# A change to a kernel

A Trainium2 kernel in raw Bass. Each change is traced through the code before it is run; then its result is given, and at the end why.

## The inputs

From the reference program:

~~~python
kernel_name = 'mk_flamingo_gated_d1_seqx_r4_c88f54'
~~~

The reference program's inputs, by name, type and shape:

~~~text
x: float32 [32, 112, 256]
ctx_1024: float32 [32, 375, 256]
g_xattn: float32 [1]
g_ffn: float32 [1]
L0_xattn_Wq: float32 [256, 256]
L0_xattn_bq: float32 [256]
L0_xattn_Wk: float32 [256, 256]
L0_xattn_bk: float32 [256]
L0_xattn_Wv: float32 [256, 256]
L0_xattn_bv: float32 [256]
L0_xattn_Wo: float32 [256, 256]
L0_xattn_bo: float32 [256]
L0_xattn_w1: float32 [64, 3]
L0_xattn_b1: float32 [64]
L0_xattn_w2: float32 [64, 64]
L0_xattn_b2: float32 [64]
L0_xattn_w3: float32 [1, 64]
L0_xattn_b3: float32 [1]
L0_ffn_w_gate: float32 [1024, 256]
L0_ffn_w_up: float32 [1024, 256]
L0_ffn_w_down: float32 [256, 1024]
~~~

## The kernel

This version passes the check below. Parts that the changes do not touch are left out, as marked.

~~~python
import math
from contextlib import ExitStack
import concourse.bass as bass
from concourse import mybir
F32 = mybir.dt.float32
BF16 = mybir.dt.bfloat16
ALU = mybir.AluOpType
ACT = mybir.ActivationFunctionType
AX = mybir.AxisListType
B, SQ, SK, D = 32, 112, 375, 256
H, DK = 16, 16
P = 128
C = D // P
HG = P // DK
KC = 3
KR = P
KEYS = [min(KR, SK - c * KR) for c in range(KC)]
SKP = KC * KR
VW = 32
F = 1024
FC = F // P
DH = 64
LOG_T_MIN, LOG_T_MAX = math.log(0.1), math.log(10.0)
EPS = 1e-5
ROUND = 1.5 * 2.0 ** 23
FLT_MAX = 3.4028234663852886e38
TWO_ONES = 1.0 + 0x3F80 / 2.0 ** 23
PARTS = 3
K_STACK = [0, 1, 2, 0, 1, 0]
STACK = len(K_STACK) * DK
MROW = STACK
SLOTS = 8
RING = 4
KRING = 6
CRING = 6
VRING = 3
SRING = 8
K_AHEAD = 2
Q_AHEAD = 2
V_LAG = 2
BACK = 26
O_LAG = 4
P_LAG = 5
LN_GROUPS = [(0, 1), (1, 4), (4, 10)]
HOMED = 4
LN2 = math.log(2.0)
TILES = B * SQ // P
GROUP = 2
EARLY_TILES = 22
EARLY_GROUPS = EARLY_TILES // GROUP
TAILED = EARLY_GROUPS + 1
HRING, XRING, T_LAG, Y_LAG, YRING = 4, 8, 2, 5, 4
ON_DVE = 7
XSC_MIN = 1e-5 * math.sqrt(EPS)
GROUPS = TILES // GROUP
TAIL = SLOTS * B + 2
def gated_block(nc, x_d, ctx_d, cst, out_d):
    qbounce = nc.dram_tensor("qbounce", (KRING, PARTS, DK * H, SQ), BF16).ap()
    x2_d = nc.dram_tensor("x2_dram", (B, SQ, D), F32).ap()
# ... lines 60 to 62 left out
    with es:
        def sb(name, shape, dt=F32):
            return es.enter_context(nc.sbuf_tensor(name, shape, dt))
        def ps(name, shape, dt=F32):
            return es.enter_context(nc.psum_tensor(name, shape, dt))
        def sem(name):
            return es.enter_context(nc.semaphore(name))
        wq, wk, wv, wo = (sb(f"w{n}_sb", [P, C, D]) for n in "qkvo")
        bq, bk = sb("bq_sb", [P, C]), sb("bk_sb", [P, C])
        bv, bo = sb("bv_sb", [P, D]), sb("bo_sb", [P, D])
        w1b = sb("w1b_sb", [P, 3, DH])
        w2t, w3b = sb("w2t_sb", [DH, DH]), sb("w3b_sb", [DH, P])
        b1, b2, b3 = sb("b1_sb", [DH, 1]), sb("b2_sb", [DH, 1]), sb("b3_sb", [P, 1])
        gx, tg, ln2 = sb("gx_sb", [P, 1]), sb("tg_sb", [P, 1]), sb("ln2_sb", [P, 1])
        ident, identb = sb("ident_sb", [P, P]), sb("identb_sb", [P, P], BF16)
        hmask = sb("hmask_sb", [P, HG])
        st1, mv = sb("st1", [SQ, B, 6]), sb("mv", [SQ, B, 2])
        rstd, vpe, sdev = sb("rstd", [SQ, B]), sb("vpe", [P, B]), sb("sdev", [P, B])
        ctxt = sb("ctxt", [P, CRING, C, SK])
        xn, xnt = sb("xn", [SQ, D]), sb("xnt", [P, C, SQ])
# ... lines 83 to 92 left out
        nmp, nmr, nmt = sb("nmp", [SQ, PARTS, H], BF16), sb("nmr", [SQ, H]), sb("nmt", [PARTS * H, SQ], BF16)
        ex = sb("ex", [P, 4, SK])
        stats = sb("stats", [SQ, RING, H, 6])
        fa, fb, fc, fd, fe = (sb(f"f{i}", [SQ, 2 * H]) for i in "abcde")
        prod, prodm = sb("prod", [P, 2, C]), sb("prodm", [P, 2, HG, C])
        hid1, hid2 = sb("hid1", [DH, 2 * H]), sb("hid2", [DH, 2 * H])
        lt, ltc = sb("lt", [P, 2 * H]), sb("ltc", [P, 2 * H])
        ct = sb("ct", [P, RING, H])
        pt = sb("pt", [P, 8, KC, SQ])
        oa = sb("oa", [P, H // 4, SQ])
        rl, on, onn, ong = sb("rl", [SQ, H]), sb("on", [SQ, D]), sb("onn", [SQ, D]), sb("ong", [SQ, D])
        ot = sb("ot", [P, C, SQ])
        xa, xm, x2 = sb("xa", [SQ, 2, D]), sb("xm", [SQ, 2, D]), sb("x2", [SQ, 2, D])
        xt = sb("xt", [P, 2, D])
        LN_REST = LN_GROUPS[-1][1]
        PAIRS = (B - LN_REST) // 2
        x_in_pt = pt[0:SQ, :, :, :].rearrange("s a c q -> s (a c q)")
        passing = [x2[:, :, :], xt[0:SQ, :, :], xm[:, :, :]]
        def x_row(b):
            return x_in_pt[:, b * D:(b + 1) * D]
        FW = D * F // P
# ... lines 114 to 131 left out
        def roomy(ring, elements, bf16=False):
            first = room_at[0]
            each = elements // 2 if bf16 else elements
            room_at[0] = first + ring * each
            view = room.ap().bitcast(BF16) if bf16 else room.ap()
            scale = 2 if bf16 else 1
            return [view[:, scale * (first + i * each):scale * (first + (i + 1) * each)] for i in range(ring)]
# ... lines 139 to 141 left out
        def in_half(h):
            return slice(h * FW // 2, (h + 1) * FW // 2)
        def halves(n):
            return [slice(0, F // 2), slice(F // 2, F)] if n == TILES - 1 else [slice(0, F)]
        def need(k):
            return (P * k + P - 1) // SQ
        def xqt(k):
            slot = k % (GROUP * TAILED)
            home, at = (in_kp, slot) if slot < 17 else (in_kf, slot - 17) if slot < EARLY_TILES else (in_ctx, slot - EARLY_TILES)
            return home[:, at * D:(at + 1) * D].rearrange("p (c r) -> p c r", c=C)
# ... lines 152 to 155 left out
        RIDE, RIDE_H, RIDE_G = SK, H // 4 * SQ, H // 4 * SQ + 2 * H
# ... lines 157 to 161 left out
        t_h3 = p_o[:, RIDE_H:RIDE_H + 2 * H]
        OT_AT = 2
        V_AT = {6: (0, V_LAG), 7: (1, V_LAG), 0: (2, V_LAG + 1)}
        V_COPY_AT = {7: (0, V_LAG), 0: (1, V_LAG + 1), 1: (2, V_LAG + 1)}
# ... lines 166 to 170 left out
        def st_home(r, i):
            return p_s[1][:, i, :] if r + BACK >= TAIL and r % 2 == 1 else p_t[i][:, :]
        def ride_of(t, m5):
            return last_ride if m5 == B - 1 else tail_ride if t >= TAIL else ride[t % 2]
        def p_xq(i):
            home = p_s[0].ap().bitcast(BF16).rearrange("p b k -> p (b k)") if i < EARLY_GROUPS else p_t[1].ap().bitcast(BF16)
            return home[:, 0:GROUP * D].rearrange("p (g c r) -> p g c r", g=GROUP, c=C)
# ... lines 178 to 188 left out
        s_prp, s_pra = sem("s_setup_pool"), sem("s_setup_act")
# ... lines 190 to 193 left out
        s_kst = [sem(f"s_kstack{i}") for i in range(KRING)]
        s_qst = [sem(f"s_qstack{i}") for i in range(KRING)]
        s_qd = sem("s_q_in_dram")
        s_s, s_max, s_e1, s_bn = sem("s_scores"), sem("s_max"), sem("s_exp1"), sem("s_bn")
        s_mp, s_mpx, s_mt, s_mtc, s_mrow = sem("s_m_split"), sem("s_m_chain"), sem("s_m_transposed"), sem("s_m_copied"), sem("s_m_rows")
        s_feat, s_fx, s_fr = sem("s_feats"), sem("s_feat_chain"), sem("s_feat_recip")
        s_h1, s_g1, s_h2, s_g2, s_h3, s_lt, s_ltx, s_c = (sem(f"s_mlp_{i}") for i in ("h1", "g1", "h2", "g2", "h3", "logt", "clip", "c"))
        s_st, s_e2, s_pv, s_oc = sem("s_scores_t"), sem("s_exp2"), sem("s_pv"), sem("s_o_copied")
        s_ob, s_rl, s_on, s_onx, s_ong = (sem(f"s_o_{i}") for i in ("back", "recip", "normed", "guard_chain", "guarded"))
        s_ott, s_otc, s_op, s_xb, s_x2 = sem("s_ot"), sem("s_ot_copied"), sem("s_o_projected"), sem("s_xb"), sem("s_x2")
        s_wl = [sem(f"s_f_weights{i}") for i in range(3)]
        s_gfl, s_abs, s_tot, s_tn, s_scl, s_fw = (sem(f"s_f_{i}") for i in (
            "gate_loaded", "abs_sums", "total", "totals_chain", "scaled", "levels"))
        s_xl2 = [sem(f"s_f_stat_tile{i}") for i in range(2)]
        s_sc0, s_raw, s_raw2, s_smallw = sem("s_f_scaled_by_pool"), sem("s_f_unclipped"), sem("s_f_unclipped_by_pool"), sem("s_setup_weights")
# ... lines 209 to 214 left out
        s_ht = [sem(f"s_f_ht{i}") for i in range(HRING)]
        s_hd = sem("s_f_last_clip")
        s_y, s_ysc, s_yc, s_yo = (sem(f"s_f_{i}") for i in ("down", "yscale", "y_scaled", "y"))
        s_xr = [sem(f"s_f_residual{i}") for i in range(XRING)]
        s_out = [sem(f"s_f_out{i}") for i in range(YRING)]
        WEIGHTS = 11
        PRP_ONES, PRP_ROWS, PRP_LN2, PRP_VA = 1, 3, 4, 4 + VRING
        WQ, IDB, TGBO, W1B = 2, 3, 1, 4
        WRAW_AT, ABS_AT, TOT_AT, VA_AT = (6, 1, 3), ((13, 14), (9, 10), (11, 12)), 15, (20, 25, 26)
        SCALE_AT, UNCLIPPED_AT, CLIP_ROWS = ((17, 19), (16, 17), (20, 21)), ((25, 26), (18, 19), (24, 24)), 6
        PAIR_AT, PAIR_BN, PAIR_AGGR, ROWS_AT = 2, 10, 11, 9
        TN_TOT, TN_SCALE, TN_TGD = 2, 3, 4
        LN_DONE = 4 * len(LN_GROUPS)
        LN_VPE, LN_ALL = LN_DONE + 1, LN_DONE + 2
        LN_AT, LN_SQRT_AT, LN_RSTD_AT = (None, -16, -6), (None, -13, -4), (None, None, -4)
        FIRST_STACK, X2_AT = -10, -8
        REST_VAR, REST_SQRT, REST_RSTD = 6 * SLOTS + 6, 6 * SLOTS + 7, 7 * SLOTS + 1
        def ln_group(x):
            return next(i for i, (first, end) in enumerate(LN_GROUPS) if first <= x < end)
        def pair_at(t, lag):
            j, off = divmod(t - PAIR_AT - lag, 3)
            return j if off == 0 and 0 <= j < PAIRS else None
        def count(per_batch, n, extra=0):
            return per_batch * n + extra
        def ring_count(per_use, n, ring):
            return per_use * (n // ring + 1)
        ORDER = ["V2", "Q", "K0", "OP", "K1", "OB", "V0", "V1"]
        OF = {"Q": Q_AHEAD, "V0": -V_LAG, "V1": -V_LAG, "V2": -V_LAG - 1, "OP": -P_LAG, "K0": K_AHEAD, "K1": K_AHEAD, "OB": -O_LAG}
        FIRST, FIRST_KEYS = 2, {-16: (0, 0), -14: (0, 1), -12: (1, 0), -10: (1, 1)}
        def k_home(f, c):
            return p_t[c] if f < FIRST else p_m
        def active(piece, n):
            return 0 <= n + OF[piece] < B
        def emptied(piece, n):
            b = n + OF[piece]
            return {
                "Q": (s_qc, count(1, b, 1)),
                "V0": (s_vc, count(3, b, 1)), "V1": (s_vc, count(3, b, 2)), "V2": (s_vc, count(3, b, 3)),
                "K0": (s_kc, count(2, b, 1)), "K1": (s_kc, count(2, b, 2)),
                "OB": (s_on, count(1, b, 1)), "OP": (s_x2, count(1, b, 1)),
            }[piece]
        def before(piece, n):
            at = ORDER.index(piece)
            while n >= -K_AHEAD:
                at -= 1
                if at < 0:
                    n, at = n - 1, SLOTS - 1
                if n >= -K_AHEAD and active(ORDER[at], n) and not (ORDER[at] in ("K0", "K1") and n + K_AHEAD < FIRST):
                    return emptied(ORDER[at], n)
            return None
        def exps_done(t, i):
            return 2 * t + i + 1
        def pair_of(n):
            return n % 2 == 0 and 2 <= n <= B
        def roomy_row(n):
            return pair_of(n) and n < B
        def queries_at(n):
            return 0 if roomy_row(n - 1) else 1
        def turned(t):
            n, p = divmod(t, SLOTS)
            x = n + 1 + Q_AHEAD if p == 7 and pair_of(n) else n + Q_AHEAD if p == 0 and not pair_of(n - 1) else B
            return x if 0 <= x < B else None
        BETWEEN = {SLOTS * (B + 3) + 4: 0, SLOTS * (B + 3) + 6: 1, SLOTS * (B + 3) + 7: 2, SLOTS * (B + 4) + 1: 3, SLOTS * (B + 4) + 2: 4, SLOTS * (B + 4) + 5: 5, SLOTS * (B + 5) + 4: 6, SLOTS * (B + 6) + 4: 7}
        X_AT, SQ_AT = TAIL, 9
        VAR_AT, SQRT_AT, RSTD_AT, RSTD_LATE = SLOTS * B + 6, SLOTS * B + 7, SLOTS * (B + 3) + 2, 18
        IDLE = {TILES: 2, TILES + 3: 1}
        LATE_AT = {10: TAILED, 13: TAILED + 1}
        def stat_slot(b):
            n = b + P_LAG + 2
            return SLOTS * n + 5 if n > B - 2 else SLOTS * (n + n % 2) + 7
        def stat_load_slot(b):
            return SLOTS * (b + P_LAG + 1) + 6 if b + P_LAG + 2 > B - 2 else SLOTS * (b + P_LAG + 2)
        def group_at(t, lag):
            i, odd = divmod(t - X_AT - lag, 2)
            return i if odd == 0 and 0 <= i < TAILED else None
        def timeline(slot, tile):
            for t in range(-SLOTS * K_AHEAD, SLOTS * (B + P_LAG + 1) + 7):
                slot(t)
                if t in BETWEEN:
                    tile(BETWEEN[t])
            for s in range(len(BETWEEN), TILES + Y_LAG + 3):
                tile(s)
        block = es.enter_context(nc.Block())
        @block.sync
        def _(sp):
            def load_ctx(b):
                sp.dma_start(ctxt[:, b % CRING], ctx_d[b].rearrange("(c p) k -> p c k", p=P)).then_inc(s_ctx[b % CRING], 16)
            def load_xa(b):
                sp.dma_start(xa[:, b % 2, :], x_d[b]).then_inc(s_xa[b % 2], 16)
            def load_w(dst, name, done):
                sp.dma_start(dst[:, :, :], cst[name].rearrange("(c p) o -> p c o", p=P)).then_inc(done, 16)
            def load_x(i):
                first, end = LN_GROUPS[i]
                sp.dma_start(x_in_pt[:, first * D:end * D].rearrange("s (b d) -> s b d", d=D), x_d[first:end].rearrange("b s d -> s b d")).then_inc(s_xs[i], 16)
# ... lines 309 to 315 left out
            def load_pair(j):
                if j >= len(passing):
                    sp.wait_ge(s_pbn, count(1, j - len(passing), 1))
                b = LN_REST + 2 * j
                sp.dma_start(passing[j % len(passing)], x_d[b:b + 2].rearrange("b s d -> s b d")).then_inc(s_xp[j % len(passing)], 16)
            def stack_first():
                for i, part in sorted(enumerate(K_STACK), key=lambda s: s[1]):
                    if i == part:
                        sp.wait_ge(*((s_kx, 1), (s_kx, 3), (s_kp2, 1))[part])
                    if i == 1:
                        bounce_q(0)
                    dst = kst[0][i * DK:(i + 1) * DK].rearrange("d (h c) k -> d h c k", c=C)[:, :, 0, 0:SK]
                    sp.dma_start(dst, kp[:, 0, 0, part, :]).then_inc(s_kst[0], 16)
            def stack_k(f, c):
                sp.wait_ge(s_kp2, count(2, f, c + 1))
                for i, part in enumerate(K_STACK):
                    dst = kst[f % KRING][i * DK:(i + 1) * DK].rearrange("d (h c) k -> d h c k", c=C)[:, :, c, 0:SK]
                    sp.dma_start(dst, kp[:, f % 2, c, part, :]).then_inc(s_kst[f % KRING], 16)
            def bounce_q(f):
                sp.wait_ge(s_qp2, count(1, f, 1))
                sp.dma_start(qbounce[f % KRING].rearrange("r (p c) q -> p r (c q)", c=C),
                             qp[:, f % 2].rearrange("p r c q -> p r (c q)")).then_inc(s_qd, 16)
            def load_group(i):
                if i >= 2:
                    sp.wait_ge(s_gx, count(4, i - 2, 1))
                for g in range(GROUP):
                    k = GROUP * i + g
                    sp.dma_start(xl[:, i % 2, g, :], x2_rows[P * k:P * (k + 1)]).then_inc(s_gl[i % 2], 16)
            def slot(t):
# ... lines 345 to 387 left out
                if 1 <= t - ROWS_AT + 1 < KRING:
                    if t == ROWS_AT:
                        sp.wait_ge(s_prp, PRP_ROWS)
                    sp.dma_start(kst[t - ROWS_AT + 1][MROW:MROW + PARTS], kst[0][MROW:MROW + PARTS]).then_inc(s_ones, 16)
                for k in range(TILES):
# ... lines 393 to 430 left out
        def _(pool):
            nc.gpsimd.memset(ones, 1.0).then_inc(s_prp, 1)
            pool.wait_ge(s_prp, PRP_ONES)
            nc.gpsimd.memset(stacks[0:MROW + PARTS, :, :, SK:SKP].rearrange("p i h k -> p (i h) k"), 0.0).then_inc(s_prp, 1)
            pool.wait_ge(s_prp, PRP_ONES + 1)
            nc.gpsimd.memset(room[MROW:MROW + PARTS, 0:H * SKP // 2], TWO_ONES).then_inc(s_prp, 1)
            pool.wait_ge(s_prp, PRP_ROWS)
            nc.gpsimd.memset(ln2[:, :], LN2).then_inc(s_prp, 1)
            pool.wait_ge(s_prp, PRP_LN2)
            def split_k(b, c):
                pool.wait_ge(s_kc, count(2, b, c + 1))
                if b == 1 and c == 0:
                    pool.wait_ge(s_kp2, 2)
                if b >= 2:
                    pool.wait_ge(s_kst[(b - 2) % KRING], ring_count(192, b - 2, KRING))
                hi, mid, lo = (kp[:, b % 2, c, i] for i in range(PARTS))
                done = count(6, b, 3 * c) if b == 0 else count(6, b, 3 * c - 3)
                nc.gpsimd.tensor_scalar(hi, kf[:, c], 1.0, 0.0, ALU.mult, ALU.add).then_inc(s_kx, 1)
                pool.wait_ge(s_kx, done + 1)
                nc.gpsimd.tensor_tensor(kf[:, c], kf[:, c], hi, ALU.subtract).then_inc(s_kx, 1)
                pool.wait_ge(s_kx, done + 2)
                nc.gpsimd.tensor_scalar(mid, kf[:, c], 1.0, 0.0, ALU.mult, ALU.add).then_inc(s_kx, 1)
                pool.wait_ge(s_kx, done + 3)
                nc.gpsimd.tensor_tensor(lo, kf[:, c], mid, ALU.subtract).then_inc(s_kp2, 1)
            def split_q(b):
# ... lines 456 to 459 left out
                done = count(3, b)
                nc.gpsimd.tensor_scalar(hi, qf[:, :, :], 1.0, 0.0, ALU.mult, ALU.add).then_inc(s_qx, 1)
                pool.wait_ge(s_qx, done + 1)
                pool.wait_ge(s_qs, count(1, b, 1))
                nc.gpsimd.tensor_tensor(qf[:, :, :], qf[:, :, :], hi, ALU.subtract).then_inc(s_qx, 1)
                pool.wait_ge(s_qx, done + 2)
                nc.gpsimd.tensor_scalar(mid, qf[:, :, :], 1.0, 0.0, ALU.mult, ALU.add).then_inc(s_qx, 1)
                pool.wait_ge(s_qx, done + 3)
                nc.gpsimd.tensor_tensor(lo, qf[:, :, :], mid, ALU.subtract).then_inc(s_qp2, 1)
            odd, even = float(SK // 2), float(SK - SK // 2)
            def slot(t):
                n, p = divmod(t, SLOTS)
                m, m5 = n - O_LAG, n - P_LAG
                if p == 0 and 0 <= n - 1 < B:
# ... lines 474 to 476 left out
                    if b > 0:
                        pool.wait_ge(s_mt, count(1, b))
                    nc.gpsimd.tensor_scalar(nmp[:, 0], src, 1.0, 0.0, ALU.mult, ALU.add).then_inc(s_mpx, 1)
                    pool.wait_ge(s_mpx, count(3, b, 1))
                    nc.gpsimd.tensor_tensor(nmr[:, :], src, nmp[:, 0], ALU.subtract).then_inc(s_mpx, 1)
                    pool.wait_ge(s_mpx, count(3, b, 2))
                    nc.gpsimd.tensor_scalar(nmp[:, 1], nmr[:, :], 1.0, 0.0, ALU.mult, ALU.add).then_inc(s_mpx, 1)
                    pool.wait_ge(s_mpx, count(3, b, 3))
                    nc.gpsimd.tensor_tensor(nmp[:, 2], nmr[:, :], nmp[:, 1], ALU.subtract).then_inc(s_mp, 1)
                if p == 1 and pair_of(n - 1):
                    j = (n - 1) // 2
                    pool.wait_ge(s_lt, j)
                    if j > 1:
                        pool.wait_ge(s_c, j - 1)
                    nc.gpsimd.tensor_scalar(ltc[:, :], lt[:, :], LOG_T_MIN, LOG_T_MAX, ALU.max, ALU.min).then_inc(s_ltx, 1)
                if p == 6 and 0 < n + K_AHEAD < B:
                    split_k(n + K_AHEAD, 1)
                if p == 1 and 0 <= m5 < B:
                    if m5 == 0:
                        pool.wait_ge(s_smallw, TGBO)
                    else:
                        pool.wait_ge(s_x2, count(1, m5))
                    pool.wait_ge(s_xm[m5 % 2], ring_count(16, m5, 2))
                    nc.gpsimd.tensor_tensor(xm[:, m5 % 2, :], xm[:, m5 % 2, :], bo[0:SQ, :], ALU.add).then_inc(s_xb, 1)
                if p == 3 and 0 < n + Q_AHEAD < B:
                    split_q(n + Q_AHEAD)
                if p == 2 and pair_of(n):
# ... lines 504 to 506 left out
                    def upto(i):
                        pool.wait_ge(s_fx, 9 * (j - 1) + i)
# ... lines 509 to 511 left out
                    else:
                        pool.wait_ge(s_h1, j - 1)
                    nc.gpsimd.tensor_scalar(fe[:, :], me, even / odd, 0.0, ALU.mult, ALU.add).then_inc(s_fx, 1)
                    nc.gpsimd.tensor_tensor(fb[:, :], me, mo, ALU.subtract).then_inc(s_fx, 1)
                    upto(1)
                    nc.gpsimd.tensor_tensor(fa[:, :], fe[:, :], mo, ALU.add).then_inc(s_fx, 1)
                    upto(3)
                    nc.gpsimd.tensor_scalar(fe[:, :], fb[:, :], even * odd / SK, 0.0, ALU.mult, ALU.add).then_inc(s_fx, 1)
                    nc.gpsimd.tensor_tensor(fc[:, :], ve, vo, ALU.add).then_inc(s_fx, 1)
                    nc.gpsimd.tensor_tensor(prod[:, :, :], sumq[:, t0:t0 + 2, :], sumk[:, t0:t0 + 2, :], ALU.mult).then_inc(s_fx, 1)
                    upto(4)
# ... lines 523 to 526 left out
                    upto(7)
                    nc.gpsimd.tensor_tensor(fc[:, :], fc[:, :], fe[:, :], ALU.add).then_inc(s_fx, 1)
                if p == 4 and pair_of(n):
                    j = n // 2
# ... lines 531 to 544 left out
                if p == 7 and 0 <= m < B:
                    pool.wait_ge(s_on, count(1, m, 1))
                    nc.gpsimd.tensor_scalar(onn[:, :], on[:, :], 0.0, -FLT_MAX, ALU.min, ALU.max).then_inc(s_onx, 1)
                    nc.gpsimd.tensor_scalar(on[:, :], on[:, :], FLT_MAX, 0.0, ALU.min, ALU.max).then_inc(s_onx, 1)
                    if m > 0:
                        pool.wait_ge(s_ott, count(1, m))
                    pool.wait_ge(s_onx, count(2, m, 2))
                    nc.gpsimd.tensor_tensor(ong[:, :], onn[:, :], on[:, :], ALU.add).then_inc(s_ong, 1)
                if t == 13:
                    pool.wait_ge(s_w, 16 * WEIGHTS)
                    pool.wait_ge(s_pra, 1)
                    nc.gpsimd.tensor_scalar(bo[:, :], bo[:, :], tg[:, 0:1], 0.0, ALU.mult, ALU.add).then_inc(s_smallw, 1)
                    for j, s in enumerate((1.0 / (SQ * SK), -1.0 / SQ, 1.0 / (SQ * (SK - 1.0) * (SK // 2) ** 2))):
                        nc.gpsimd.tensor_scalar(w1b[:, j], w1b[:, j], s, 0.0, ALU.mult, ALU.add).then_inc(s_smallw, 1)
                for h in range(2):
                    if t == SCALE_AT[0][h]:
                        pool.wait_ge(s_tn, TN_SCALE)
                        nc.gpsimd.tensor_scalar(wraw[0][:, in_half(h)], wraw[0][:, in_half(h)], wscale[:, 0:1], ROUND, ALU.mult, ALU.add).then_inc(s_sc0, 1)
                if t == UNCLIPPED_AT[2][1]:
                    pool.wait_ge(s_scl, 4)
                    nc.gpsimd.tensor_scalar(wq8[2][:, in_half(1)], wraw[2][:, in_half(1)], 1.0, -ROUND, ALU.mult, ALU.add).then_inc(s_raw2, 1)
                for i in range(VRING):
                    if t == VA_AT[i]:
                        pool.wait_ge(s_raw, (2, 3, 3)[i])
                        if i == 2:
                            pool.wait_ge(s_raw2, 1)
                        pool.wait_ge(s_prp, PRP_LN2 + i)
                        nc.gpsimd.memset(va[i][:, :, :, DK:VW], 1.0).then_inc(s_prp, 1)
                j = n - CLIP_ROWS
                if p == 7 and 0 <= j < 6:
                    i, h = (1, 2, 0)[j // 2], j % 2
                    pool.wait_ge(s_raw, 5)
                    pool.wait_ge(s_raw2, 1)
                    nc.gpsimd.tensor_scalar(wq8[i][:, in_half(h)], wq8[i][:, in_half(h)], 1.0, -1.0, ALU.min, ALU.max).then_inc(s_fw, 1)
                i = group_at(t, 2)
                if i is not None:
                    quant_group(i)
            def quant_group(i):
                pool.wait_ge(s_gr, count(1, i, 1))
                if i == 0:
                    pool.wait_ge(s_qd, 16 * B)
                nc.gpsimd.tensor_scalar(fxn[:, i % 2], fxn[:, i % 2], ROUND + 127.0, ROUND - 128.0, ALU.min, ALU.max).then_inc(s_gk, 1)
                pool.wait_ge(s_gk, count(1, i, 1))
                if i >= 2:
                    pool.wait_ge(s_gt, count(1, i - 2, 1))
                nc.gpsimd.tensor_scalar(fxq[:, i % 2], fxn[:, i % 2], 1.0, -ROUND, ALU.mult, ALU.add).then_inc(s_gq, 1)
            def tile(s):
                n = s - 1
                if 0 <= n < TILES:
# ... lines 594 to 596 left out
                    half = halves(n)[0]
                    nc.gpsimd.tensor_scalar(hr[n % HRING][:, half], hr[n % HRING][:, half], ROUND + 127.0, ROUND - 128.0, ALU.min, ALU.max).then_inc(s_hcl, 1)
                    pool.wait_ge(s_hcl, count(1, n, 1))
                    nc.gpsimd.tensor_scalar(hq[n % HRING][:, half], hr[n % HRING][:, half], 1.0, -ROUND, ALU.mult, ALU.add).then_inc(s_hq, 1)
                n = s - Y_LAG - 1
                if 0 <= n < TILES - ON_DVE:
                    pool.wait_ge(s_yc, count(1, n, 1))
                    pool.wait_ge(s_xr[n % XRING], ring_count(16, n, XRING))
                    if n >= YRING:
                        pool.wait_ge(s_out[n % YRING], ring_count(16, n - YRING, YRING))
                    nc.gpsimd.tensor_tensor(yo[n % YRING], ty[n % 2], xr[n % XRING], ALU.add).then_inc(s_yo, 1)
                if s - 2 in LATE_AT:
                    quant_group(LATE_AT[s - 2])
            timeline(slot, tile)
        @block.vector
        def _(dve):
            steps = [0]
            def chain(ins, done, at):
                steps[0] += 1
                ins.then_inc(done, 1)
                dve.wait_ge(done, at)
            def ln_stats(i):
                first, end = LN_GROUPS[i]
                dve.wait_ge(s_xs[i], 16)
                for b in range(first, end):
                    last = nc.vector.bn_stats(st1[:, b], x_row(b))
                chain(last, s_ln, count(4, i, 1))
                for b in range(first, end):
                    last = nc.vector.bn_aggr(mv[:, b], st1[:, b])
                chain(last, s_ln, count(4, i, 2))
                chain(nc.vector.tensor_scalar(vpe[0:SQ, first:end], mv[:, first:end, 1], EPS, None, ALU.add), s_ln, count(4, i, 3))
            def ln_rstd(i):
                first, end = LN_GROUPS[i]
                dve.wait_ge(s_lnq, i + 1)
                chain(nc.vector.reciprocal(rstd[:, first:end], sdev[0:SQ, first:end]), s_ln, count(4, i, 4))
# ... lines 632 to 637 left out
            def split_first_q():
                lo, mid, hi = (qp[:, 0, i] for i in range(PARTS))
                chain(nc.vector.tensor_copy(hi, qf[:, :, :]), s_qx, 1)
                dve.wait_ge(s_qs, 1)
                chain(nc.vector.tensor_tensor(qf[:, :, :], qf[:, :, :], hi, ALU.subtract), s_qx, 2)
                chain(nc.vector.tensor_copy(mid, qf[:, :, :]), s_qx, 3)
                nc.vector.tensor_tensor(lo, qf[:, :, :], mid, ALU.subtract).then_inc(s_qp2, 1)
            def split_first_k():
                hi, mid, lo = (kp[:, 0, 1, i] for i in range(PARTS))
                dve.wait_ge(s_kc, 2)
                chain(nc.vector.tensor_copy(hi, kf[:, 1]), s_kd, 1)
                chain(nc.vector.tensor_tensor(kf[:, 1], kf[:, 1], hi, ALU.subtract), s_kd, 2)
                chain(nc.vector.tensor_copy(mid, kf[:, 1]), s_kd, 3)
                dve.wait_ge(s_kp2, 1)
                nc.vector.tensor_tensor(lo, kf[:, 1], mid, ALU.subtract).then_inc(s_kp2, 1)
            def setup(t):
# ... lines 654 to 681 left out
                if t == REST_VAR:
                    dve.wait_ge(s_pag, PAIRS)
                    nc.vector.tensor_scalar(vpe[0:SQ, LN_REST:B], mv[:, LN_REST:B, 1], EPS, None, ALU.add).then_inc(s_ln, 1)
                if t == REST_RSTD:
                    dve.wait_ge(s_lnq, len(LN_GROUPS) + 1)
                    nc.vector.reciprocal(rstd[:, LN_REST:B], sdev[0:SQ, LN_REST:B]).then_inc(s_ln, 1)
            def slot(t):
                n, p = divmod(t, SLOTS)
                m, m5 = n - O_LAG, n - P_LAG
                def copy_v(b, ch):
                    if ch == 0 and b < VRING:
                        dve.wait_ge(s_prp, PRP_LN2 + b + 1)
                    if ch == 0 and b >= VRING:
                        dve.wait_ge(s_pv, count(4, b - VRING, 4))
                    dve.wait_ge(s_vmm, count(3, b, ch + 1))
                    nc.vector.tensor_tensor(va[b % VRING][0:KEYS[ch], ch, :, 0:DK], p_m[0:KEYS[ch], 0:D].rearrange("k (h d) -> k h d", d=DK),
                                            bv[0:KEYS[ch], :].rearrange("k (h d) -> k h d", d=DK), ALU.add).then_inc(s_vc, 1)
                if p in V_COPY_AT:
                    ch, lag = V_COPY_AT[p]
# ... lines 701 to 705 left out
                if p == queries_at(n) + 1 and 0 <= n + Q_AHEAD < B:
# ... lines 707 to 710 left out
                    nc.vector.tensor_tensor(qf[:, :, :], p_m[:, 0:C * SQ].rearrange("p (c q) -> p c q", c=C),
                                            bq[:, :].unsqueeze(2).to_broadcast([P, C, SQ]), ALU.add).then_inc(s_qc, 1)
                    dve.wait_ge(s_qc, count(1, b, 1))
                    nc.vector.tensor_reduce(sumq[:, b % SRING, :], qf[:, :, :], axis=AX.X, op=ALU.add).then_inc(s_qs, 1)
                if p == 4 and 0 <= m5 < B:
                    dve.wait_ge(s_op, count(1, m5, 1))
# ... lines 717 to 719 left out
                    nc.vector.scalar_tensor_tensor(out=x2[:, m5 % 2, :], in0=p_m[0:SQ, 0:D], scalar=tg[0:SQ, 0:1], in1=xm[:, m5 % 2, :],
                                                   op0=ALU.mult, op1=ALU.add).then_inc(s_x2, 1)
                if p == 6 and 0 <= m < B:
                    ob = p_m[0:SQ, 0:H * VW].rearrange("q (h v) -> q h v", v=VW)
# ... lines 724 to 728 left out
                    nc.vector.tensor_tensor(on[:, :].rearrange("q (h d) -> q h d", d=DK), ob[:, :, 0:DK],
                                            rl[:, :].unsqueeze(2).to_broadcast([SQ, H, DK]), ALU.mult).then_inc(s_on, 1)
                if p == 4 and pair_of(n):
                    j = n // 2
                    dve.wait_ge(s_fx, 9 * (j - 1) + 3)
                    nc.vector.reciprocal(fa[:, :], fa[:, :]).then_inc(s_fr, 1)
                if 0 <= t - 2 < SLOTS * B:
                    nb, pb = divmod(t - 2, SLOTS)
                    for i in range(2):
                        dve.wait_ge(s_e1, exps_done(t - 2, i))
                        last = nc.vector.bn_stats(stats[:, nb % RING, 2 * pb + i], ex[0:SQ, 2 * (t % 2) + i, :])
                    last.then_inc(s_bn, 1)
                if 0 <= t < SLOTS * B:
# ... lines 742 to 766 left out
                if t == TOT_AT:
                    dve.wait_ge(s_tot, 1)
                    nc.vector.tensor_scalar(wtot[:, :], p_t[0][:, 0:3], 1.0 / (D * F), None, ALU.mult).then_inc(s_tn, 1)
                    dve.wait_ge(s_tn, 1)
                    nc.vector.tensor_scalar(wtot[:, :], wtot[:, :], 1e-5, None, ALU.max).then_inc(s_tn, 1)
                    dve.wait_ge(s_tn, TN_TOT)
                    nc.vector.reciprocal(wscale[:, :], wtot[:, :]).then_inc(s_tn, 1)
# ... lines 774 to 785 left out
            def rows_var(first, end, j):
                dve.wait_ge(s_ag, end)
                nc.vector.tensor_scalar(vpe2[:, first:end], mv2[:, first:end, 1], EPS, None, ALU.add).then_inc(s_ln2, 1)
            def rows_scale(first, end, j):
                dve.wait_ge(s_sq2, j + 1)
                nc.vector.reciprocal(rstd2[:, first:end], sdev2[:, first:end]).then_inc(s_ln2, 1)
                dve.wait_ge(s_ln2, count(3, j, 2))
                dve.wait_ge(s_gx, count(4, end // GROUP))
                nc.vector.tensor_tensor(rstd2[:, first:end], rstd2[:, first:end], xsc[:, first:end], ALU.mult).then_inc(s_ln2, 1)
                dve.wait_ge(s_ln2, count(3, j, 3))
                nc.vector.tensor_scalar(gsc[:, first:end], rstd2[:, first:end], wtot[:, 0:1], None, ALU.mult).then_inc(s_gs, 1)
                nc.vector.tensor_scalar(usc[:, first:end], rstd2[:, first:end], wtot[:, 1:2], None, ALU.mult).then_inc(s_gs, 1)
# ... lines 798 to 881 left out
        def _(act):
            def load_w(dst, name, done):
                act.dma_start(dst[:, :, :], cst[name].rearrange("(c p) o -> p c o", p=P)).then_inc(done, 16)
            def load(dst, name, done):
                act.dma_start(dst[:, :], cst[name]).then_inc(done, 16)
            def root(first, end):
                nc.scalar.activation(sdev[0:SQ, first:end], vpe[0:SQ, first:end], ACT.Sqrt).then_inc(s_lnq, 1)
            def stack_first():
                act.wait_ge(s_prp, PRP_ONES + 1)
                for i, part in sorted(enumerate(K_STACK), key=lambda s: s[1]):
                    if i == part:
                        act.wait_ge(*((s_kd, 1), (s_kd, 3), (s_kp2, 2))[part])
                    dst = kst[0][i * DK:(i + 1) * DK].rearrange("d (h c) k -> d h c k", c=C)[:, :, 1, 0:SK]
                    act.dma_start(dst, kp[:, 0, 1, part, :]).then_inc(s_kst[0], 16)
# ... lines 896 to 903 left out
            def slot(t):
# ... lines 905 to 908 left out
                if t == 0:
                    act.wait_ge(s_gfl, 32)
                    nc.scalar.activation(tg[:, :], gx[:, :], ACT.Tanh).then_inc(s_pra, 1)
                    nc.scalar.activation(tgf[:, :], gf[:, :], ACT.Tanh).then_inc(s_pra, 1)
                if t == -2:
# ... lines 914 to 931 left out
                def copy_k():
                    c = (p - 3) // 2
                    if f == 0 and c == 0:
                        act.wait_ge(s_bk, 16)
                    act.wait_ge(s_kmm, count(2, f, c + 1))
                    if f > 0:
                        act.wait_ge(s_kp2, count(2, f - 1, c + 1))
                    nc.scalar.activation(kf[:, c], k_home(f, c)[:, 0:SK], ACT.Identity, bias=bk[:, c:c + 1],
                                         accum_out=sumk[:, f % SRING, c:c + 1]).then_inc(s_kc, 1)
# ... lines 941 to 947 left out
                if p == 7 and pair_of(n):
                    act.wait_ge(s_h2, n // 2)
                    if n > 2:
                        act.wait_ge(s_h3, n // 2 - 1)
                    nc.scalar.activation(hid2[:, :], t_h2, ACT.Gelu, bias=b2[:, 0:1]).then_inc(s_g2, 1)
                if t == REST_SQRT:
                    act.wait_ge(s_ln, LN_VPE)
                    root(LN_REST, B)
                if t == SQRT_AT:
                    act.wait_ge(s_ln2, 1)
                    nc.scalar.activation(sdev2[:, 0:EARLY_TILES], vpe2[:, 0:EARLY_TILES], ACT.Sqrt).then_inc(s_sq2, 1)
                if p == 0 and pair_of(n - 1):
                    act.wait_ge(s_h3, (n - 1) // 2)
                    if n > 3:
                        act.wait_ge(s_ltx, (n - 1) // 2 - 1)
                    nc.scalar.activation(lt[:, :], t_h3, ACT.Identity, bias=b3[:, 0:1]).then_inc(s_lt, 1)
                if p == 2 and pair_of(n - 1):
                    if n == 3:
                        act.wait_ge(s_prp, PRP_LN2)
                    act.wait_ge(s_ltx, (n - 1) // 2)
                    r0 = (n - 3) % RING
                    nc.scalar.activation(ct[:, r0:r0 + 2].rearrange("p b h -> p (b h)"), ltc[:, :], ACT.Exp, scale=-1.0, bias=ln2[:, 0:1]).then_inc(s_c, 1)
                if p == 2 and 0 <= n - 1 < B:
                    b = n - 1
                    act.wait_ge(s_mt, count(1, b, 1))
                    if b > 0:
                        act.wait_ge(s_mrow, count(16, b))
                    nc.scalar.copy(nmt[:, :], t_m).then_inc(s_mtc, 1)
# ... lines 976 to 981 left out
                if 0 <= r < SLOTS * B:
# ... lines 983 to 985 left out
                    for i in range(2):
                        h = 2 * pr + i
                        act.wait_ge(s_st, count(2 * SLOTS, nr, h + 1))
                        if h == 0 and nr % 2 == 0:
                            act.wait_ge(s_c, nr // 2 + 1)
                        if r == 0 and i == 0:
                            act.wait_ge(s_raw, 5)
                        nc.scalar.activation(pt[:, (2 * r + i) % 8], st_home(r, i)[:, 0:KC * SQ].rearrange("k (c q) -> k c q", c=KC), ACT.Exp,
                                             scale=ct[:, nr % RING, h:h + 1]).then_inc(s_e2, 1)
                if 0 <= t - 1 < SLOTS * B:
                    ne, pe_ = divmod(t - 1, SLOTS)
# ... lines 997 to 999 left out
                    for i in range(2):
                        h = 2 * pe_ + i
                        nc.scalar.activation(ex[0:SQ, 2 * ((t - 1) % 2) + i, :], p_s[(t - 1) % 2][0:SQ, i, 0:SK], ACT.Exp,
                                             bias=nm[:, ne % RING, h:h + 1]).then_inc(s_e1, 1)
                if copying and 0 < t < BACK:
                    copy_k()
                for i in (1, 2, 0):
                    for h in range(2):
# ... lines 1008 to 1011 left out
                        if t == SCALE_AT[i][h] and i > 0:
                            act.wait_ge(s_tn, TN_SCALE)
                            nc.scalar.activation(wraw[i][:, half], wraw[i][:, half], ACT.Copy, scale=wscale[:, i:i + 1], bias=ROUND).then_inc(s_scl, 1)
                        if t == UNCLIPPED_AT[i][h] and (i, h) != (2, 1):
                            if i == 0:
# ... lines 1017 to 1031 left out
            def round_group(i):
                act.wait_ge(s_gx, count(4, i, 4))
                for g in range(GROUP):
                    k = GROUP * i + g
                    last = nc.scalar.activation(fxn[:, i % 2, g], fxn[:, i % 2, g], ACT.Copy, scale=xinv[:, k:k + 1], bias=ROUND)
                last.then_inc(s_gr, 1)
# ... lines 1038 to 1069 left out
        def _(pe):
# ... lines 1071 to 1073 left out
            def take(piece, n):
                free = before(piece, n)
                if free is not None:
                    pe.wait_ge(*free)
            def first_key(f, c):
                if f == 0 and c == 0:
                    pe.wait_ge(s_wk, 16)
                if c == 0:
                    pe.wait_ge(s_ctx[f], 16)
                if f > 0:
                    pe.wait_ge(s_kc, count(2, f - 1, c + 1))
                for k in range(C):
                    last = nc.tensor.matmul(p_t[c][:, 0:SK], wk[:, k, c * P:(c + 1) * P], ctxt[:, f, k, :], start=(k == 0), stop=(k == C - 1))
                last.then_inc(s_kmm, 1)
            def slot(t):
# ... lines 1089 to 1142 left out
                def scores_t():
                    nr, pr = divmod(r, SLOTS)
                    if pr == 0:
                        pe.wait_ge(s_mrow, count(16, nr, 16))
                        if nr == 0:
                            pe.wait_ge(s_prp, PRP_ROWS)
                            pe.wait_ge(s_ones, 16 * (KRING - 1))
                            pe.wait_ge(s_tn, 1)
                    for i in range(2):
                        h = 2 * pr + i
                        same = r - 1 if t <= TAIL else r - 2
                        if t == TAIL + 1:
                            pe.wait_ge(s_e1, 2 * SLOTS * B)
                        elif r > 0:
                            pe.wait_ge(s_e2, 2 * same + i + 1)
                        for c in range(KC):
                            last = mm(st_home(r, i)[:, c * SQ:(c + 1) * SQ], kst[nr % KRING][:, h, c * KR:(c + 1) * KR], qst[nr % KRING][:, h, :], start=True, stop=True)
                        last.then_inc(s_st, 1)
                weighted = 0 <= g < SLOTS * B and g % 2 == 1
                if 0 <= r < SLOTS * B and t >= TAIL:
                    scores_t()
                if p == 1 and pair_of(n - 1):
                    pe.wait_ge(s_lt, (n - 1) // 2)
                if p == 3 and 0 <= n - 1 < B:
                    pe.wait_ge(s_mtc, count(1, n - 1, 1))
                if weighted and p != 7:
                    pv()
                if p == 1 and 0 <= n - 1 < B:
                    if n == 1:
                        pe.wait_ge(s_pre, IDB)
                    if 0 <= n - O_LAG - 1:
                        pe.wait_ge(s_oc, min(n - O_LAG, B))
                    pe.wait_ge(s_mp, count(1, n - 1, 1))
                    nc.tensor.transpose(t_m, nmp[:, :, :].rearrange("q r h -> q (r h)"), identb[0:SQ, 0:SQ]).then_inc(s_mt, 1)
                if p == 7 and pair_of(n):
                    pe.wait_ge(s_g1, n // 2)
                    mm(t_h2, w2t[:, :], hid1[:, :], start=True, stop=True).then_inc(s_h2, 1)
                if p == queries_at(n) and active("Q", n):
                    take("Q", n)
                    if n + Q_AHEAD == 0:
                        pe.wait_ge(s_pre, WQ)
                    pe.wait_ge(s_xtc, count(1, n + Q_AHEAD, 1))
                    for c in range(C):
# ... lines 1186 to 1188 left out
                def value(ch, v, row):
                    take(f"V{ch}", row)
                    if v == 0 and ch == 0:
                        pe.wait_ge(s_w, 16 * WEIGHTS)
                    for k in range(C):
                        last = mm(p_m[0:KEYS[ch], 0:D], ctxt[:, v % CRING, k, ch * KR:ch * KR + KEYS[ch]], wv[:, k, :], start=(k == 0), stop=(k == C - 1))
                    last.then_inc(s_vmm, 1)
# ... lines 1196 to 1255 left out
            def transpose_group(i):
                pe.wait_ge(s_gq, count(1, i, 1))
                if i > 0:
                    pe.wait_ge(s_gc, count(1, i))
                for g in range(GROUP):
                    for c in range(C):
                        last = nc.tensor.transpose(p_xq(i)[:, g, c, :], fxq[:, i % 2, g, c * P:(c + 1) * P], identb[:, :])
                last.then_inc(s_gt, 1)
            def product(dst, wm, n):
                for hf in range(2):
                    for k in range(C):
                        last = nc.tensor.matmul(dst[:, hf, :], xqt(n)[:, k, :], wq8[wm][:, k * F + hf * 512:k * F + (hf + 1) * 512],
                                                start=(k == 0), stop=(k == C - 1))
                return last
# ... lines 1270 to 1309 left out
def kernel(x, ctx_1024, g_xattn, g_ffn, L0_xattn_Wq, L0_xattn_bq, L0_xattn_Wk, L0_xattn_bk, L0_xattn_Wv, L0_xattn_bv,
# ... lines 1311 to 1315 left out
    def rows(a, n=P):
        a = np.asarray(a).reshape(-1)
        return np.broadcast_to(a, (n, a.size))
    def by_tile(w):
        w = np.asarray(w)
        return w.reshape(HG, C, DK, -1).transpose(1, 2, 0, 3).reshape(D, -1)
    arrays = {
# ... lines 1323 to 1332 left out
        "ident": np.eye(P, dtype=np.float32), "hmask": np.tile(np.eye(HG, dtype=np.float32), (DK, 1)),
# ... lines 1334 to 1336 left out
    aps = {k[:-5]: nc.dram_tensor(k, a.shape, mybir.dt.from_np(a.dtype), kind="ExternalInput").ap() for k, a in arrays.items()}
    out = nc.dram_tensor("out_dram", (B, SQ, D), F32, kind="ExternalOutput").ap()
# ... lines 1339 to 1341 left out
~~~

## The check

Each version is built for the chip and then run in the instruction-level simulator with its race detector on. The run must end, and the outputs must be finite and agree with the reference within bounds. A version can fail by a data race, a semaphore race, a deadlock, NaN or inf, wrong values, a read of memory that it has not written, or a refusal by the build. The simulator fills memory that was never written with NaN and refuses most reads of bytes that still belong to an earlier tile. The race detector takes semaphore waits and drains, with what follows from them, as order. Queue order serves between TensorE's matmuls and transposes, except in the row-tile case below; on another engine it does not order a compute instruction's write after an earlier compute instruction's read, whatever the distance. It also counts as data races, when nothing orders them, two engines on one PSUM bank and 32-partition quadrant, reads included; two matmuls from different row tiles of one tiling mode into one bank and quadrant; and two Pool instructions in which different Q7 cores both read or both write the same 16 partitions, the cores being counted from each operand's start partition. A wait on an engine's compute instruction covers its earlier compute instructions. Most reads of SBUF or PSUM bytes last written under another tensor's name are refused, padding included.

## Change 1, to the kernel above

~~~diff
--- before.py
+++ after.py
@@ -73,7 +73,7 @@
         w1b = sb("w1b_sb", [P, 3, DH])
         w2t, w3b = sb("w2t_sb", [DH, DH]), sb("w3b_sb", [DH, P])
         b1, b2, b3 = sb("b1_sb", [DH, 1]), sb("b2_sb", [DH, 1]), sb("b3_sb", [P, 1])
-        gx, tg, ln2 = sb("gx_sb", [P, 1]), sb("tg_sb", [P, 1]), sb("ln2_sb", [P, 1])
+        gx, tg = sb("gx_sb", [P, 1]), sb("tg_sb", [P, 1])
         ident, identb = sb("ident_sb", [P, P]), sb("identb_sb", [P, P], BF16)
         hmask = sb("hmask_sb", [P, HG])
         st1, mv = sb("st1", [SQ, B, 6]), sb("mv", [SQ, B, 2])
@@ -96,7 +96,8 @@
         fa, fb, fc, fd, fe = (sb(f"f{i}", [SQ, 2 * H]) for i in "abcde")
         prod, prodm = sb("prod", [P, 2, C]), sb("prodm", [P, 2, HG, C])
         hid1, hid2 = sb("hid1", [DH, 2 * H]), sb("hid2", [DH, 2 * H])
-        lt, ltc = sb("lt", [P, 2 * H]), sb("ltc", [P, 2 * H])
+        ltc = sb("ltc", [P, 2 * H])
+        b3c, t_lo, t_hi = sb("b3c", [P, 1]), sb("t_lo", [P, 1]), sb("t_hi", [P, 1])
         ct = sb("ct", [P, RING, H])
         pt = sb("pt", [P, 8, KC, SQ])
         oa = sb("oa", [P, H // 4, SQ])
@@ -197,7 +198,7 @@
         s_s, s_max, s_e1, s_bn = sem("s_scores"), sem("s_max"), sem("s_exp1"), sem("s_bn")
         s_mp, s_mpx, s_mt, s_mtc, s_mrow = sem("s_m_split"), sem("s_m_chain"), sem("s_m_transposed"), sem("s_m_copied"), sem("s_m_rows")
         s_feat, s_fx, s_fr = sem("s_feats"), sem("s_feat_chain"), sem("s_feat_recip")
-        s_h1, s_g1, s_h2, s_g2, s_h3, s_lt, s_ltx, s_c = (sem(f"s_mlp_{i}") for i in ("h1", "g1", "h2", "g2", "h3", "logt", "clip", "c"))
+        s_h1, s_g1, s_h2, s_g2, s_h3, s_ltc, s_c = (sem(f"s_mlp_{i}") for i in ("h1", "g1", "h2", "g2", "h3", "logt_clipped", "c"))
         s_st, s_e2, s_pv, s_oc = sem("s_scores_t"), sem("s_exp2"), sem("s_pv"), sem("s_o_copied")
         s_ob, s_rl, s_on, s_onx, s_ong = (sem(f"s_o_{i}") for i in ("back", "recip", "normed", "guard_chain", "guarded"))
         s_ott, s_otc, s_op, s_xb, s_x2 = sem("s_ot"), sem("s_ot_copied"), sem("s_o_projected"), sem("s_xb"), sem("s_x2")
@@ -218,8 +219,8 @@
         s_xr = [sem(f"s_f_residual{i}") for i in range(XRING)]
         s_out = [sem(f"s_f_out{i}") for i in range(YRING)]
         WEIGHTS = 11
-        PRP_ONES, PRP_ROWS, PRP_LN2, PRP_VA = 1, 3, 4, 4 + VRING
-        WQ, IDB, TGBO, W1B = 2, 3, 1, 4
+        PRP_ONES, PRP_ROWS, PRP_VA = 1, 3, 3 + VRING
+        WQ, IDB, TGBO, W1B, B3 = 2, 3, 1, 4, 7
         WRAW_AT, ABS_AT, TOT_AT, VA_AT = (6, 1, 3), ((13, 14), (9, 10), (11, 12)), 15, (20, 25, 26)
         SCALE_AT, UNCLIPPED_AT, CLIP_ROWS = ((17, 19), (16, 17), (20, 21)), ((25, 26), (18, 19), (24, 24)), 6
         PAIR_AT, PAIR_BN, PAIR_AGGR, ROWS_AT = 2, 10, 11, 9
@@ -435,8 +436,6 @@
             pool.wait_ge(s_prp, PRP_ONES + 1)
             nc.gpsimd.memset(room[MROW:MROW + PARTS, 0:H * SKP // 2], TWO_ONES).then_inc(s_prp, 1)
             pool.wait_ge(s_prp, PRP_ROWS)
-            nc.gpsimd.memset(ln2[:, :], LN2).then_inc(s_prp, 1)
-            pool.wait_ge(s_prp, PRP_LN2)
             def split_k(b, c):
                 pool.wait_ge(s_kc, count(2, b, c + 1))
                 if b == 1 and c == 0:
@@ -483,12 +482,6 @@
                     nc.gpsimd.tensor_scalar(nmp[:, 1], nmr[:, :], 1.0, 0.0, ALU.mult, ALU.add).then_inc(s_mpx, 1)
                     pool.wait_ge(s_mpx, count(3, b, 3))
                     nc.gpsimd.tensor_tensor(nmp[:, 2], nmr[:, :], nmp[:, 1], ALU.subtract).then_inc(s_mp, 1)
-                if p == 1 and pair_of(n - 1):
-                    j = (n - 1) // 2
-                    pool.wait_ge(s_lt, j)
-                    if j > 1:
-                        pool.wait_ge(s_c, j - 1)
-                    nc.gpsimd.tensor_scalar(ltc[:, :], lt[:, :], LOG_T_MIN, LOG_T_MAX, ALU.max, ALU.min).then_inc(s_ltx, 1)
                 if p == 6 and 0 < n + K_AHEAD < B:
                     split_k(n + K_AHEAD, 1)
                 if p == 1 and 0 <= m5 < B:
@@ -556,6 +549,8 @@
                     nc.gpsimd.tensor_scalar(bo[:, :], bo[:, :], tg[:, 0:1], 0.0, ALU.mult, ALU.add).then_inc(s_smallw, 1)
                     for j, s in enumerate((1.0 / (SQ * SK), -1.0 / SQ, 1.0 / (SQ * (SK - 1.0) * (SK // 2) ** 2))):
                         nc.gpsimd.tensor_scalar(w1b[:, j], w1b[:, j], s, 0.0, ALU.mult, ALU.add).then_inc(s_smallw, 1)
+                    for dst, s in ((b3c, LN2), (t_lo, LOG_T_MIN), (t_hi, LOG_T_MAX)):
+                        nc.gpsimd.tensor_scalar(dst[:, :], b3[:, :], -1.0, s, ALU.mult, ALU.add).then_inc(s_smallw, 1)
                 for h in range(2):
                     if t == SCALE_AT[0][h]:
                         pool.wait_ge(s_tn, TN_SCALE)
@@ -568,7 +563,7 @@
                         pool.wait_ge(s_raw, (2, 3, 3)[i])
                         if i == 2:
                             pool.wait_ge(s_raw2, 1)
-                        pool.wait_ge(s_prp, PRP_LN2 + i)
+                        pool.wait_ge(s_prp, PRP_ROWS + i)
                         nc.gpsimd.memset(va[i][:, :, :, DK:VW], 1.0).then_inc(s_prp, 1)
                 j = n - CLIP_ROWS
                 if p == 7 and 0 <= j < 6:
@@ -690,7 +685,7 @@
                 m, m5 = n - O_LAG, n - P_LAG
                 def copy_v(b, ch):
                     if ch == 0 and b < VRING:
-                        dve.wait_ge(s_prp, PRP_LN2 + b + 1)
+                        dve.wait_ge(s_prp, PRP_ROWS + b + 1)
                     if ch == 0 and b >= VRING:
                         dve.wait_ge(s_pv, count(4, b - VRING, 4))
                     dve.wait_ge(s_vmm, count(3, b, ch + 1))
@@ -732,6 +727,14 @@
                     j = n // 2
                     dve.wait_ge(s_fx, 9 * (j - 1) + 3)
                     nc.vector.reciprocal(fa[:, :], fa[:, :]).then_inc(s_fr, 1)
+                if p == 0 and pair_of(n - 1):
+                    j = (n - 1) // 2
+                    if j == 1:
+                        dve.wait_ge(s_smallw, B3)
+                    else:
+                        dve.wait_ge(s_c, j - 1)
+                    dve.wait_ge(s_h3, j)
+                    nc.vector.tensor_scalar(ltc[:, :], t_h3, t_lo[:, 0:1], t_hi[:, 0:1], ALU.max, ALU.min).then_inc(s_ltc, 1)
                 if 0 <= t - 2 < SLOTS * B:
                     nb, pb = divmod(t - 2, SLOTS)
                     for i in range(2):
@@ -956,17 +959,10 @@
                 if t == SQRT_AT:
                     act.wait_ge(s_ln2, 1)
                     nc.scalar.activation(sdev2[:, 0:EARLY_TILES], vpe2[:, 0:EARLY_TILES], ACT.Sqrt).then_inc(s_sq2, 1)
-                if p == 0 and pair_of(n - 1):
-                    act.wait_ge(s_h3, (n - 1) // 2)
-                    if n > 3:
-                        act.wait_ge(s_ltx, (n - 1) // 2 - 1)
-                    nc.scalar.activation(lt[:, :], t_h3, ACT.Identity, bias=b3[:, 0:1]).then_inc(s_lt, 1)
-                if p == 2 and pair_of(n - 1):
-                    if n == 3:
-                        act.wait_ge(s_prp, PRP_LN2)
-                    act.wait_ge(s_ltx, (n - 1) // 2)
+                if p == 1 and pair_of(n - 1):
+                    act.wait_ge(s_ltc, (n - 1) // 2)
                     r0 = (n - 3) % RING
-                    nc.scalar.activation(ct[:, r0:r0 + 2].rearrange("p b h -> p (b h)"), ltc[:, :], ACT.Exp, scale=-1.0, bias=ln2[:, 0:1]).then_inc(s_c, 1)
+                    nc.scalar.activation(ct[:, r0:r0 + 2].rearrange("p b h -> p (b h)"), ltc[:, :], ACT.Exp, scale=-1.0, bias=b3c[:, 0:1]).then_inc(s_c, 1)
                 if p == 2 and 0 <= n - 1 < B:
                     b = n - 1
                     act.wait_ge(s_mt, count(1, b, 1))
@@ -1162,7 +1158,7 @@
                 if 0 <= r < SLOTS * B and t >= TAIL:
                     scores_t()
                 if p == 1 and pair_of(n - 1):
-                    pe.wait_ge(s_lt, (n - 1) // 2)
+                    pe.wait_ge(s_ltc, (n - 1) // 2)
                 if p == 3 and 0 <= n - 1 < B:
                     pe.wait_ge(s_mtc, count(1, n - 1, 1))
                 if weighted and p != 7:
~~~

### Trace

1. Hunks in order.
 - Tile `ln2` goes; `lt` goes; `b3c`, `t_lo`, `t_hi` ([P, 1], SBUF) arrive.
 - `s_lt` and `s_ltx` merge into `s_ltc`.
 - `PRP_LN2` goes, `PRP_VA` becomes 6, `B3 = 7` arrives.
 - Pool loses the `ln2` memset and the clip at p 1; it gains three `tensor_scalar` on `b3` at t 13.
 - The `va` memsets and `copy_v` use `PRP_ROWS` as base.
 - DVE gains a clip of `t_h3` (PSUM `p_o`) at p 0.
 - ACT loses the Identity at p 0; its Exp moves from p 2 to p 1 with bias `b3c`.
 - PE at p 1 waits `s_ltc`.

2. Arithmetic. Before: lt = h3 + b3, clipped to [LO, HI], then exp(-clip + LN2). After: `t_lo` = -b3 + LO, `t_hi` = -b3 + HI, u = min(max(h3, t_lo), t_hi), which equals clip(h3 + b3) - b3. The Exp gives exp(-u + LN2 - b3) = exp(-clip + LN2). The same function, up to fp32 rounding.

3. Counts of `s_prp`. Memsets: ones gives 1, padding 2, TWO_ONES 3. `va[0]` waits 3 and makes 4, `va[1]` 5, `va[2]` 6. `copy_v(b, 0)` waits 3 + b + 1 = 4, 5, 6. `PRP_VA` = 6 matches. ACT's `stack_first` waits 2 and PE waits 3, both still reached.

4. Counts of `s_smallw`. At t 13: bo 1, `w1b` 2 to 4, then `b3c` 5, `t_lo` 6, `t_hi` 7. `B3 = 7` is the last. Existing waits at 1 and 4 are met by the same increments of the same engine, so the extra three do not blur them. The new Pool instructions read `b3` after `pool.wait_ge(s_w, 16 * WEIGHTS)`. Is the load of `b3` among the 11? The load line is left out. The old ACT reader had the `s_h3` chain near it, which runs through PE's own `s_w` wait; that fits `b3` counting in `s_w`. The three outputs are distinct tiles, and no neighbour touches them.

5. Operands of the new DVE instruction. One PSUM tensor input `t_h3` [128, 32] fp32 and two SBUF [P, 1] pointer scalars, both fp32. The Trainium skill's page on VectorE demands one dtype for two pointer scalars, which holds. All start at partition 0. The output is in SBUF. Legal.

6. First trip, n = 3, t = 24, j = 1. DVE waits `s_smallw` 7 (Pool finished t 13, with no dependence on this slot), then `s_h3` 1, and writes `ltc`. ACT at t 25 waits `s_ltc` 1, reads `ltc` and `b3c`; `b3c` is ordered through DVE's wait for 7. At t 27, r = 0, ACT waits `s_c` 1 before reading `ct`. Middle trip, n = 17, j = 8: DVE waits `s_c` 7, so the Exp that read `ltc` is done. Last trip, n = 33, t = 264, j = 16: ACT's Exp is at t 265, r = 240 at t 267 waits `s_c` 16. Every read is fed.

7. Does ACT's overwrite of `ct` still follow its own earlier reads? Queue order would not serve. `ct[r0]` at n holds batch n-3 and replaces n-7 and n-6; the last read of batch n-6 was at t = 8(n-6)+7+27 = 8(n-2)+2. The old route was the wait for `s_ltx`. The new route is `s_ltc`, DVE's `s_h3`, PE's third matmul fed by `hid2`, and hence the gelu at p 7 of row n-1, later on ACT's queue than those reads. The PE wait on `s_g2` is in left-out lines, but that matmul cannot read `hid2` correctly without it. Covered.

8. Removed waits. ACT loses `s_h3`, `s_ltx` and `s_prp` 4. The rewrite of `hid2` has its own `act.wait_ge(s_h3, n // 2 - 1)`. `kf` is guarded by `s_kp2`. Pool loses `s_lt` and `s_c`; its later reads of ACT data go by their own waits, such as `s_kc` and `s_raw`, and the feature buffers by `s_h1` and `s_fx`. No printed access leaned on the removed ones alone.

9. PSUM bank of `t_h3`. Columns 448 to 480 of `p_o`. PE must not write the bank while DVE reads: at p 1 `pe.wait_ge(s_ltc, (n - 1) // 2)` stands before `pv()` and before the transpose into `t_m`. Could ACT touch `p_o` during DVE's read? ACT's reads of that bank are of `pv` results or of whatever rides there. The copy of `t_m` at p 2 follows `s_mt`, which PE issues after its `s_ltc` wait. The copy that raises `s_oc` has its placement left out; before the next batch's weighted product PE must see it done, and the h3 matmul then carries it to DVE. The printed waits separate DVE and ACT where they can be followed.

10. Did PE use `s_lt` for other ACT reads? It covered ACT up to p 0; `s_ltc` covers ACT only up to the gelu at p 7. Score banks have their own waits, such as `pe.wait_ge(s_e2, 2 * same + i + 1)`; `t_h2` was read by that gelu. Nothing printed depends on the difference.

11. Can DVE's new wait make a cycle? DVE now stops at t = 8n for `s_h3`, before its max and `bn_stats` of that slot. Where `roomy_row(n - 1)` holds, as at n = 3, the clip sits after `copy_v` for ch 2. At n = 3, `queries_at(3)` is 0, as `roomy_row(2)` holds; PE's Q at p 0 calls `take("Q", 3)`, which waits `s_vc` 3, the copy of V2. That copy stands at DVE's p 0 in such a row, before the new wait. So even if PE issued the h3 matmul after Q in slot 24, Q would not make PE wait for DVE's slot 25. If h3 stands before Q in slot 24 or earlier, there is no cycle, because h3 needs only the gelu at p 7, whose inputs come from slot 23. The line that issues h3 is left out of PE's slot, and so is the call of V2. The printed lines do not show where h3 stands; its place on PE stays the largest open risk.

12. Weighing. Values, counts, operand rules and write-after-read chains all close. The riskiest new access is DVE's read of `t_h3` in `p_o`, closed by `dve.wait_ge(s_h3, j)` before it and `pe.wait_ge(s_ltc, ...)` after it. The remaining danger is a hang at t 24 if h3 stands on PE behind a wait that needs DVE past its clip, which nothing printed establishes. The forecast is a pass.

Verdict before the run: it passes the check (chance of passing: 77 in 100).

### Result

The version passed the check. It also gave the right result on a Trainium2 chip.

## Why change 1 passed

A near version produced NaN or inf:

~~~text
NonfiniteError: dt.float32@p_o_set+448:[[512, 128], [1, 32]]_acted has 4096 nonfinite elements, 100%
~~~

From that version to this one (the hunks that bear on the fault; 4 others are left out):

~~~diff
--- before.py
+++ after.py
@@ -21,5 +21,5 @@
 FC = F // P
 DH = 64
-C_MIN, C_MAX = 2.0 / 10.0, 2.0 / 0.1
+LOG_T_MIN, LOG_T_MAX = math.log(0.1), math.log(10.0)
 EPS = 1e-5
 ROUND = 1.5 * 2.0 ** 23
@@ -482,9 +483,4 @@
                     pool.wait_ge(s_mpx, count(3, b, 3))
                     nc.gpsimd.tensor_tensor(nmp[:, 2], nmr[:, :], nmp[:, 1], ALU.subtract).then_inc(s_mp, 1)
-                if p == 1 and pair_of(n - 1):
-                    j = (n - 1) // 2
-                    r0 = (n - 3) % RING
-                    pool.wait_ge(s_cw, j)
-                    nc.gpsimd.tensor_scalar(ct[:, r0:r0 + 2].rearrange("p b h -> p (b h)"), ctw[:, :], C_MIN, C_MAX, ALU.max, ALU.min).then_inc(s_c, 1)
                 if p == 6 and 0 < n + K_AHEAD < B:
                     split_k(n + K_AHEAD, 1)
@@ -554,5 +550,6 @@
                     for j, s in enumerate((1.0 / (SQ * SK), -1.0 / SQ, 1.0 / (SQ * (SK - 1.0) * (SK // 2) ** 2))):
                         nc.gpsimd.tensor_scalar(w1b[:, j], w1b[:, j], s, 0.0, ALU.mult, ALU.add).then_inc(s_smallw, 1)
-                    nc.gpsimd.tensor_scalar(b3[:, :], b3[:, :], -1.0, LN2, ALU.mult, ALU.add).then_inc(s_smallw, 1)
+                    for dst, s in ((b3c, LN2), (t_lo, LOG_T_MIN), (t_hi, LOG_T_MAX)):
+                        nc.gpsimd.tensor_scalar(dst[:, :], b3[:, :], -1.0, s, ALU.mult, ALU.add).then_inc(s_smallw, 1)
                 for h in range(2):
                     if t == SCALE_AT[0][h]:
@@ -731,4 +728,12 @@
                     dve.wait_ge(s_fx, 9 * (j - 1) + 3)
                     nc.vector.reciprocal(fa[:, :], fa[:, :]).then_inc(s_fr, 1)
+                if p == 0 and pair_of(n - 1):
+                    j = (n - 1) // 2
+                    if j == 1:
+                        dve.wait_ge(s_smallw, B3)
+                    else:
+                        dve.wait_ge(s_c, j - 1)
+                    dve.wait_ge(s_h3, j)
+                    nc.vector.tensor_scalar(ltc[:, :], t_h3, t_lo[:, 0:1], t_hi[:, 0:1], ALU.max, ALU.min).then_inc(s_ltc, 1)
                 if 0 <= t - 2 < SLOTS * B:
                     nb, pb = divmod(t - 2, SLOTS)
@@ -955,11 +960,8 @@
                     act.wait_ge(s_ln2, 1)
                     nc.scalar.activation(sdev2[:, 0:EARLY_TILES], vpe2[:, 0:EARLY_TILES], ACT.Sqrt).then_inc(s_sq2, 1)
-                if p == 0 and pair_of(n - 1):
-                    act.wait_ge(s_h3, (n - 1) // 2)
-                    if n == 3:
-                        act.wait_ge(s_smallw, B3)
-                    else:
-                        act.wait_ge(s_c, (n - 1) // 2 - 1)
-                    nc.scalar.activation(ctw[:, :], t_h3, ACT.Exp, scale=-1.0, bias=b3[:, 0:1]).then_inc(s_cw, 1)
+                if p == 1 and pair_of(n - 1):
+                    act.wait_ge(s_ltc, (n - 1) // 2)
+                    r0 = (n - 3) % RING
+                    nc.scalar.activation(ct[:, r0:r0 + 2].rearrange("p b h -> p (b h)"), ltc[:, :], ACT.Exp, scale=-1.0, bias=b3c[:, 0:1]).then_inc(s_c, 1)
                 if p == 2 and 0 <= n - 1 < B:
                     b = n - 1
~~~

The easiest place to break is the range of the Exp argument. The line that keeps it right is `nc.vector.tensor_scalar(ltc[:, :], t_h3, t_lo[:, 0:1], t_hi[:, 0:1], ALU.max, ALU.min)`. It clips before the Exp. With bias `b3c` the exponent is LN2 minus the clipped log temperature, so it stays between about -1.61 and 3.00 and the result between 0.2 and 20.

The near version moved the clip behind the function. ACT ran `nc.scalar.activation(ctw[:, :], t_h3, ACT.Exp, scale=-1.0, bias=b3[:, 0:1])` on the raw MLP output, and Pool then applied `C_MIN`, `C_MAX`. On paper the two orders agree, since Exp is monotone. In fp32 an exponent above about 88.7 gives inf. The message names the activated result of `p_o` at offset 448, which is `RIDE_H`, with 4096 = 128 x 32 elements: the whole of `t_h3`, all nonfinite. Likely every raw log temperature was below about -88; its values are not printed. The later `ALU.min` would have turned inf into 20, but the check refuses a nonfinite value on the way. The deciding rule comes from the stated check and the message.

The trace in hindsight. The forecast was right. Step 2 decided the values: it shows that the new clip equals the old one shifted by `b3`. It did not ask why the clip must stand before the Exp, and step 12 named the PSUM read as the riskiest access, so the range of the exponent was never tested. Step 3 recounts correctly. Steps 4, 9 and 11 rested on left-out lines: the load of `b3`, the copy that raises `s_oc`, and the place of the h3 matmul on PE. The passing run settles all three in the simulator: no hang at t 24, no race on `p_o`, and `b3` loaded in time. The chip run gave the right result.

To carry over. When a change reorders a clip and an Exp, or folds a bias across them, check the range that reaches the Exp and not only the algebra: a clip behind it cannot keep the intermediate finite.
